# A change to a kernel

A Trainium2 kernel in Tile for eight cores. Each change is traced through the code before it is run; then its result is given, and at the end why.

## The inputs

From the reference program:

~~~python
kernel_name = 'mk_seq_postln_d1_jaxref_r4_2717a1'
~~~

The reference program's inputs, by name, type and shape, before any split over the cores:

~~~text
L0_attn_x: bfloat16 [16, 1024, 256]
L0_attn_Wq: bfloat16 [256, 256]
L0_attn_bq: bfloat16 [256]
L0_attn_Wk: bfloat16 [256, 256]
L0_attn_bk: bfloat16 [256]
L0_attn_Wv: bfloat16 [256, 256]
L0_attn_bv: bfloat16 [256]
L0_attn_Wo: bfloat16 [256, 256]
L0_attn_bo: bfloat16 [256]
L0_ffn_W1: bfloat16 [1024, 256]
L0_ffn_b1: bfloat16 [1024]
L0_ffn_W2: bfloat16 [256, 1024]
L0_ffn_b2: bfloat16 [256]
~~~

## The kernel

This version passes the check below. Lines that stand in the diff are not repeated here, as marked.

~~~python
import math
import numpy as np
import ml_dtypes
import concourse.bass as bass
from concourse import mybir
BF = mybir.dt.bfloat16
F32 = mybir.dt.float32
AF = mybir.ActivationFunctionType
OP = mybir.AluOpType
AX = mybir.AxisListType
PSUM = bass.MemoryType.PSUM
B, S, D, H, HD, DFF = 2, 1024, 256, 16, 16, 1024
EPS_LN = 1e-5
EPS_Q = 1e-5
ALPHA = 1.3
def input_shard_spec():
    return {"L0_attn_x": (("core_a", "core_b", "hbm"), None, None)}
def _tables():
    inv = 1.0 / 10000.0 ** (np.arange(0, HD, 2, dtype=np.float32) / HD)
    fr = np.outer(np.arange(S, dtype=np.float32), inv.astype(np.float32))
    cos, sin = np.cos(fr), np.sin(fr)
    j = (np.arange(128) % HD) // 2
# ... lines 23 to 48 stand in the diff
        const = es.enter_context(tc.tile_pool(name="const", bufs=1))
        big = es.enter_context(tc.tile_pool(name="big", bufs=1))
        work = es.enter_context(tc.tile_pool(name="work", bufs=2))
# ... lines 52 to 340 stand in the diff
            hT = work.tile([128, 8, 512], BF, name="hT", bufs=1)
            for f in range(8):
                ps = msb()
                for c in range(2):
# ... lines 345 to 367 stand in the diff
        def send(b, qc, ob):
            ev = work.tile([128, 8, 4, D], BF, name="ev", bufs=1)
            with tc.collective(replica_groups=[list(range(8))], shared_outs=[ev[:]], sems=1) as cc:
                (recv,) = cc.sems
# ... lines 372 to 423 stand in the diff
~~~

## The check

Each version is built for the chip and then run in the instruction-level simulator with its race detector on. The run must end, and the outputs must be finite and agree with the reference within bounds. A version can fail by a data race, a semaphore race, a deadlock, NaN or inf, wrong values, a read of memory that it has not written, or a refusal by the build. The simulator fills memory that was never written with NaN and refuses most reads of bytes that still belong to an earlier tile. Tile gives a tile its slot at its first write; tiles of one tag take their slots in the order in which the code first writes them, while other ready work may be reordered; a deadlock over slots is found when the kernel is built.

## Change 1, to the kernel above

~~~diff
--- before.py
+++ after.py
@@ -23,26 +23,33 @@
     sign = np.where(np.arange(128) % 2 == 0, -1.0, 1.0)
     ct = cos[:, j].T.astype(np.float32)
     st = (sin[:, j].T * sign[:, None]).astype(np.float32)
-    return np.ascontiguousarray(ct), np.ascontiguousarray(st)
+    tab = np.stack([ct.reshape(128, 2, 512), st.reshape(128, 2, 512)], axis=2)
+    return np.ascontiguousarray(tab.reshape(128, 2048))
+def _selectors():
+    p = np.arange(128)
+    r = p % 32
+    sel = np.zeros((128, 8 + 256), np.float32)
+    for par in range(2):
+        own = (r // 16) == par
+        slot = r == (16 if par == 0 else 0)
+        sel[:, par * 4 + 0] = own
+        sel[:, par * 4 + 1] = slot
+        sel[:, par * 4 + 2] = ~slot
+        for i in range(128):
+            if own[i]:
+                sel[i, 8 + par * 128 + (i // 32) * 32 + (16 if par == 0 else 0)] = -ALPHA / 256.0
+    return sel
 def kernel(tc, ins, outs):
     nc = tc.nc
     x_d = ins["L0_attn_x"]
     out_d = outs[0]
     bf = ml_dtypes.bfloat16
-    ct_np, st_np = _tables()
-    ident_np = np.eye(128, dtype=np.float32).astype(bf)
-    swap_np = np.zeros((128, 128), np.float32)
-    swap_np[np.arange(128) ^ 1, np.arange(128)] = 1.0
-    swap_np = swap_np.astype(bf)
-    hsel = np.zeros((128, 2, 16), np.float32)
-    for m in range(2):
-        for p in range(128):
-            hsel[p, m, m * 8 + p // 16] = -ALPHA / 256.0
-    ident_d = nc.inline_tensor(ident_np, name="c_ident")
-    swap_d = nc.inline_tensor(swap_np, name="c_swap")
-    cos_d = nc.inline_tensor(ct_np, name="c_cos")
-    sin_d = nc.inline_tensor(st_np, name="c_sin")
-    hsel_d = nc.inline_tensor(hsel.reshape(128, 32), name="c_hsel")
+    idm_np = np.zeros((128, 256), np.float32)
+    idm_np[:, 0:128] = np.eye(128)
+    idm_np[np.arange(128) ^ 1, 128 + np.arange(128)] = 1.0
+    idm_d = nc.inline_tensor(idm_np.astype(bf), name="c_idm")
+    tab_d = nc.inline_tensor(_tables(), name="c_tab")
+    sel_d = nc.inline_tensor(_selectors(), name="c_sel")
     import contextlib
     es = contextlib.ExitStack()
     with es:
@@ -52,289 +59,309 @@
         ptp = es.enter_context(tc.tile_pool(name="ptp", bufs=4))
         small = es.enter_context(tc.tile_pool(name="small", bufs=4))
         ps_s = es.enter_context(tc.tile_pool(name="ps_s", bufs=2, space=PSUM))
-        ps_o = es.enter_context(tc.tile_pool(name="ps_o", bufs=2, space=PSUM))
-        ps_m = es.enter_context(tc.tile_pool(name="ps_m", bufs=2, space=PSUM))
-        ident = const.tile([128, 128], BF, name="ident")
-        nc.sync.dma_start(out=ident[:], in_=ident_d[:, :])
-        xs = []
+        ps_o = es.enter_context(tc.tile_pool(name="ps_o", bufs=1, space=PSUM))
+        ps_m = es.enter_context(tc.tile_pool(name="ps_m", bufs=1, space=PSUM))
+        idm = const.tile([128, 2, 128], BF, name="idm")
+        nc.scalar.dma_start(out=idm[:], in_=idm_d[:, :].rearrange("p (r e) -> p r e", r=2))
+        ident, swap = idm[:, 0, :], idm[:, 1, :]
+        w_nat = {nm: work.tile([128, 2, D], BF, name=f"wn_{nm}", bufs=1) for nm in ("q", "k", "v", "o")}
+        def load_w(eng, nm):
+            eng.dma_start(out=w_nat[nm][:], in_=ins[f"L0_attn_W{nm}"][:, :].rearrange("(t p) d -> p t d", p=128))
+        xs = [[big.tile([128, 4, D], BF, name=f"xs{b}{n}") for n in range(2)] for b in range(B)]
+        def load_x(eng, b, n):
+            eng.dma_start(out=xs[b][n][:], in_=x_d[b, n * 512:(n + 1) * 512, :].rearrange("(t p) d -> p t d", p=128))
+        tab = [const.tile([128, 2, 512], F32, name=f"tab{n}") for n in range(2)]
+        bcol = const.tile([128, 3, 2], BF, name="bcol")
+        sel = const.tile([128, 8 + 256], F32, name="sel")
+        load_w(nc.sync, "k")
+        load_x(nc.sync, 0, 0)
+        load_w(nc.scalar, "q")
+        nc.scalar.dma_start(out=tab[0][:], in_=tab_d[:, 0:1024].rearrange("p (r s) -> p r s", r=2))
+        for i, nm in ((0, "q"), (1, "k")):
+            nc.gpsimd.dma_start(out=bcol[:, i, :], in_=ins[f"L0_attn_b{nm}"][:].rearrange("(m p) -> p m", p=128))
+        load_x(nc.sync, 0, 1)
+        nc.sync.dma_start(out=sel[:], in_=sel_d[:, :])
+        nc.sync.dma_start(out=tab[1][:], in_=tab_d[:, 1024:2048].rearrange("p (r s) -> p r s", r=2))
+        load_w(nc.sync, "v")
+        load_w(nc.sync, "o")
+        for n in range(2):
+            load_x(nc.sync, 1, n)
+        w1n = work.tile([128, 8, D], BF, name="w1n", bufs=1)
+        nc.sync.dma_start(out=w1n[:], in_=ins["L0_ffn_W1"][:, :].rearrange("(t p) d -> p t d", p=128))
+        w2n = work.tile([128, 2, DFF], BF, name="w2n", bufs=1)
+        nc.sync.dma_start(out=w2n[:], in_=ins["L0_ffn_W2"][:, :].rearrange("(t p) f -> p t f", p=128))
+        warm = const.tile([128, 1], F32, name="warm")
+        nc.vector.memset(warm[:], 0.0)
+        nc.scalar.activation(out=warm[:], in_=warm[:], func=AF.Exp)
+        ones_row = const.tile([1, 128], BF, name="ones_row")
+        nc.gpsimd.memset(ones_row[:], 1.0)
+        ones_sq = const.tile([128, 128], F32, name="ones_sq")
+        nc.gpsimd.memset(ones_sq[:], 1.0)
+        V, kT, qT, xT = [], [], [], []
         for b in range(B):
-            t = big.tile([128, 8, D], BF, name=f"xs{b}")
-            for hf in range(2):
-                eng = nc.sync if hf == 0 else nc.scalar
-                eng.dma_start(
-                    out=t[:, hf * 4:(hf + 1) * 4, :],
-                    in_=x_d[b, hf * 512:(hf + 1) * 512, :].rearrange("(t p) d -> p t d", p=128))
-            xs.append(t)
-            if b == 0:
-                w_nat = {}
-                for i, nm in enumerate(("q", "k", "v", "o")):
-                    w = work.tile([128, 2, D], BF, name=f"wn_{nm}", bufs=1)
-                    (nc.sync if i % 2 else nc.scalar).dma_start(
-                        out=w[:], in_=ins[f"L0_attn_W{nm}"][:, :].rearrange("(t p) d -> p t d", p=128))
-                    w_nat[nm] = w
-                swap = const.tile([128, 128], BF, name="swap")
-                nc.sync.dma_start(out=swap[:], in_=swap_d[:, :])
-                bcol = const.tile([128, 3, 2], BF, name="bcol")
-                for i, nm in enumerate(("q", "k", "v")):
-                    nc.gpsimd.dma_start(out=bcol[:, i, :], in_=ins[f"L0_attn_b{nm}"][:].rearrange("(m p) -> p m", p=128))
-                cos = const.tile([128, S], F32, name="cos")
-                nc.sync.dma_start(out=cos[:], in_=cos_d[:, :])
-                sin = const.tile([128, S], F32, name="sin")
-                nc.scalar.dma_start(out=sin[:], in_=sin_d[:, :])
-                hselt = const.tile([128, 2, 16], F32, name="hselt")
-                nc.gpsimd.dma_start(out=hselt[:], in_=hsel_d[:, :].rearrange("p (m h) -> p m h", m=2))
+            v_ = [big.tile([128, 2, H, HD + 1], BF, name=f"V{b}{t}") for t in range(4)]
+            for t in v_:
+                nc.gpsimd.memset(t[:, :, :, HD:HD + 1], 1.0)
+            V.append(v_)
+            kT.append([[big.tile([128, 512], BF, name=f"kT{b}{g}{n}") for n in range(2)] for g in range(4)])
+            qT.append([[big.tile([128, 512], BF, name=f"qT{b}{g}{n}") for n in range(2)] for g in range(4)])
+            xT.append([big.tile([128, 2, 512], BF, name=f"xT{b}{n}") for n in range(2)])
+        nc.gpsimd.dma_start(out=bcol[:, 2, :], in_=ins["L0_attn_bv"][:].rearrange("(m p) -> p m", p=128))
         b1c = const.tile([128, 8], BF, name="b1c")
         nc.gpsimd.dma_start(out=b1c[:], in_=ins["L0_ffn_b1"][:].rearrange("(m p) -> p m", p=128))
         rows = const.tile([1, 2, D], BF, name="rows")
         nc.gpsimd.dma_start(out=rows[:, 0, :], in_=ins["L0_attn_bo"][:].rearrange("(o d) -> o d", o=1))
         nc.gpsimd.dma_start(out=rows[:, 1, :], in_=ins["L0_ffn_b2"][:].rearrange("(o d) -> o d", o=1))
-        w1n = work.tile([128, 8, D], BF, name="w1n", bufs=1)
-        nc.sync.dma_start(out=w1n[:], in_=ins["L0_ffn_W1"][:, :].rearrange("(t p) d -> p t d", p=128))
-        w2n = work.tile([128, 2, DFF], BF, name="w2n", bufs=1)
-        nc.sync.dma_start(out=w2n[:], in_=ins["L0_ffn_W2"][:, :].rearrange("(t p) f -> p t f", p=128))
-        ones_row = const.tile([1, 128], BF, name="ones_row")
-        nc.gpsimd.memset(ones_row[:], 1.0)
-        ones_sq = const.tile([128, 128], F32, name="ones_sq")
-        nc.gpsimd.memset(ones_sq[:], 1.0)
-        epsln = const.tile([128, 1], F32, name="epsln")
-        nc.gpsimd.memset(epsln[:], EPS_LN)
-        warm = const.tile([128, 1], F32, name="warm")
-        nc.scalar.activation(out=warm[:], in_=epsln[:], func=AF.Exp)
-        kT, qT, V, xT = [], [], [], []
-        for b in range(B):
-            k_ = big.tile([128, 4, S], BF, name=f"kT{b}")
-            nc.gpsimd.memset(k_[:], 1.0)
-            kT.append(k_)
-            q_ = big.tile([128, 4, S], BF, name=f"qT{b}")
-            nc.gpsimd.memset(q_[:], 0.0)
-            qT.append(q_)
-            v_ = big.tile([128, 8, H, HD + 1], BF, name=f"V{b}")
-            nc.gpsimd.memset(v_[:], 1.0)
-            V.append(v_)
-            xT.append(big.tile([128, 2, S], BF, name=f"xT{b}"))
         def msb():
             return ps_m.tile([128, 512], F32, name="ms")
         def msbf(shape):
             return ps_m.tile(shape, BF, name="ms")
+        def pro():
+            return ps_s.tile([128, 3, 512], F32, name="sc")
         wT = {}
-        def prep_qk(nm):
+        for nm in ("q", "k"):
+            wT[nm] = [const.tile([128, 2, 2, 128], BF, name=f"wT_{nm}{m}") for m in range(2)]
+        def prep_qk(nm, m, early=False):
             w = w_nat[nm]
-            t = const.tile([128, 2, 2, D], BF, name=f"wT_{nm}")
-            ps = msbf([128, 2, 2, D])
-            for r, idm in enumerate((ident, swap)):
+            t = wT[nm][m]
+            ps = ps_s.tile([128, 3, 1024], BF, name="sc")[:, 0, 0:512] if early else msbf([128, 512])[:]
+            for r in range(2):
                 for c in range(2):
-                    for et in range(2):
-                        nc.tensor.transpose(ps[:, r, c, et * 128:(et + 1) * 128], w[:, et, c * 128:(c + 1) * 128], idm[:])
-            nc.vector.tensor_copy(out=t[:], in_=ps[:])
-            wT[nm] = t
-        def prep_plain(nm):
+                    o = (r * 2 + c) * 128
+                    nc.tensor.transpose(ps[:, o:o + 128], w[:, m, c * 128:(c + 1) * 128], idm[:, r, :])
+            dst = t[:].rearrange("p r c e -> p (r c e)")
+            if early:
+                nc.scalar.copy(out=dst, in_=ps)
+            else:
+                nc.vector.tensor_copy(out=dst, in_=ps)
+        def prep_plain(nm, eng=None):
             w = w_nat[nm]
             t = const.tile([128, 2, D], BF, name=f"wT_{nm}")
             ps = msbf([128, 2, D])
             for c in range(2):
                 for et in range(2):
-                    nc.tensor.transpose(ps[:, c, et * 128:(et + 1) * 128], w[:, et, c * 128:(c + 1) * 128], ident[:])
-            nc.vector.tensor_copy(out=t[:], in_=ps[:])
+                    nc.tensor.transpose(ps[:, c, et * 128:(et + 1) * 128], w[:, et, c * 128:(c + 1) * 128], ident)
+            if eng is nc.scalar:
+                nc.scalar.copy(out=t[:], in_=ps[:])
+            else:
+                nc.vector.tensor_copy(out=t[:], in_=ps[:])
             wT[nm] = t
-        def xt_piece(b, c):
-            ps = msbf([128, S])
-            for t in range(8):
-                nc.tensor.transpose(ps[:, t * 128:(t + 1) * 128], xs[b][:, t, c * 128:(c + 1) * 128], ident[:])
-            nc.vector.tensor_copy(out=xT[b][:, c, :], in_=ps[:])
+        def xt_piece(b, n, early=False):
+            ps = ps_s.tile([128, 3, 1024], BF, name="sc")[:, 0:2, 0:512] if early else msbf([128, 2, 512])[:]
+            for c in range(2):
+                for t in range(4):
+                    nc.tensor.transpose(ps[:, c, t * 128:(t + 1) * 128], xs[b][n][:, t, c * 128:(c + 1) * 128], ident)
+            if early:
+                nc.scalar.copy(out=xT[b][n][:, 0, :], in_=ps[:, 0, :])
+                nc.vector.tensor_copy(out=xT[b][n][:, 1, :], in_=ps[:, 1, :])
+            else:
+                nc.vector.tensor_copy(out=xT[b][n][:], in_=ps)
         bias2 = const.tile([128, 2, 2, 2], F32, name="bias2")
         def prep_bias():
             ps = msb()
-            for i in range(2):
-                for r, idm in enumerate((ident, swap)):
-                    o = (i * 2 + r) * 2
-                    nc.tensor.matmul(ps[:, o:o + 2], idm[:], bcol[:, i, :], start=True, stop=True)
-            nc.vector.tensor_copy(out=bias2[:].rearrange("p a b c -> p (a b c)"), in_=ps[:, 0:8])
+            for r in range(2):
+                nc.tensor.matmul(ps[:, r * 4:r * 4 + 4], idm[:, r, :], bcol[:, 0:2, :].rearrange("p i m -> p (i m)"), start=True, stop=True)
+            nc.vector.tensor_copy(out=bias2[:].rearrange("p i r m -> p r i m"), in_=ps[:, 0:8].rearrange("p (r i m) -> p r i m", r=2, i=2))
         bo_bc = const.tile([128, D], F32, name="bo_bc")
         b2_bc = const.tile([128, D], F32, name="b2_bc")
         def prep_rows():
             bvb = const.tile([128, 2, 128], BF, name="bvb")
             for c in range(2):
                 nc.gpsimd.tensor_copy(out=bvb[:, c, :], in_=bcol[:, 2, c:c + 1].to_broadcast([128, 128]))
+            yield
             ps = msb()
             for c in range(2):
                 nc.tensor.matmul(ps[:, 0:D], bvb[:, c, :], wT["o"][:, c, :], start=(c == 0), stop=False)
             nc.tensor.matmul(ps[:, 0:D], ones_row[:], rows[:, 0, :], start=False, stop=True)
             nc.vector.tensor_copy(out=bo_bc[:], in_=ps[:, 0:D])
+            yield
             ps = msb()
             nc.tensor.matmul(ps[:, 0:D], ones_row[:], rows[:, 1, :], start=True, stop=True)
             nc.vector.tensor_copy(out=b2_bc[:], in_=ps[:, 0:D])
+            yield
         comp = {}
-        def proj_piece(b, nm, m, n):
+        def proj(b, nm, m, n, early=False):
             i = 0 if nm == "q" else 1
-            if (b, nm, m) not in comp:
-                comp[(b, nm, m)] = work.tile([128, S], BF, name=f"cp_{nm}{m}")
-            cp = comp[(b, nm, m)]
-            sl = slice(n * 512, (n + 1) * 512)
+            cp = work.tile([128, 512], BF, name=f"cp_{nm}{m}{n}")
+            comp[(b, nm, m, n)] = cp
             ab = []
-            for r, tab in enumerate((cos, sin)):
-                ps = msb()
+            big_ps = pro() if early else None
+            for r in range(2):
+                ps = big_ps[:, r, :] if early else msb()[:]
                 for c in range(2):
-                    nc.tensor.matmul(ps[:], wT[nm][:, r, c, m * 128:(m + 1) * 128], xT[b][:, c, sl], start=(c == 0), stop=(c == 1))
+                    nc.tensor.matmul(ps, wT[nm][m][:, r, c, :], xT[b][n][:, c, :], start=(c == 0), stop=(c == 1))
                 t = work.tile([128, 512], F32, name=f"rope{r}")
-                nc.vector.scalar_tensor_tensor(out=t[:], in0=ps[:], scalar=bias2[:, i, r, m:m + 1], in1=tab[:, sl], op0=OP.add, op1=OP.mult)
+                nc.vector.scalar_tensor_tensor(out=t[:], in0=ps, scalar=bias2[:, i, r, m:m + 1], in1=tab[n][:, r, :], op0=OP.add, op1=OP.mult)
                 ab.append(t)
-            nc.gpsimd.tensor_tensor(out=cp[:, sl], in0=ab[0][:], in1=ab[1][:], op=OP.add)
-            dst = kT[b] if nm == "k" else qT[b]
-            for hh in range(8):
-                g, r4 = m * 2 + hh // 4, hh % 4
-                nc.sync.dma_start(out=dst[32 * r4:32 * r4 + 16, g, sl], in_=cp[hh * 16:hh * 16 + 16, sl])
+                if r == 0:
+                    yield
+            eng = nc.vector if early else nc.gpsimd
+            eng.tensor_tensor(out=cp[:], in0=ab[0][:], in1=ab[1][:], op=OP.add)
+            yield
+        def k_split(b, m, par, n):
+            nc.vector.tensor_scalar(out=kT[b][m * 2 + par][n][:], in0=comp[(b, "k", m, n)][:], scalar1=sel[:, par * 4:par * 4 + 1], scalar2=sel[:, par * 4 + 1:par * 4 + 2], op0=OP.mult, op1=OP.add)
         wsel = {}
         def wsel_piece(b, m):
             ks = small.tile([128, 1], F32, name="ks")
-            nc.vector.tensor_reduce(out=ks[:], in_=comp[(b, "k", m)][:, 0:256], axis=AX.X, op=OP.add, apply_absolute_value=True)
-            w = work.tile([128, 16], BF, name=f"wsel{m}")
-            nc.vector.tensor_scalar(out=w[:], in0=hselt[:, m, :], scalar1=ks[:], scalar2=None, op0=OP.mult)
+            nc.vector.tensor_reduce(out=ks[:], in_=comp[(b, "k", m, 0)][:, 0:256], axis=AX.X, op=OP.add, apply_absolute_value=True)
+            w = work.tile([128, 2, 128], BF, name=f"wsel{m}")
+            nc.vector.tensor_scalar(out=w[:].rearrange("p a e -> p (a e)"), in0=sel[:, 8:264], scalar1=ks[:], scalar2=None, op0=OP.mult)
             wsel[(b, m)] = w
-        def shift_piece(b, n):
-            sl = slice(n * 512, (n + 1) * 512)
+        absq = {}
+        def abs_piece(b, m, n):
+            aq = work.tile([128, 512], BF, name=f"aq{m}")
+            cq = comp[(b, "q", m, n)]
+            nc.vector.scalar_tensor_tensor(out=aq[:], in0=cq[:], scalar=-1.0, in1=cq[:], op0=OP.mult, op1=OP.max)
+            absq[(b, m, n)] = aq
+        def q_split(b, m, par, n, early=False):
+            ps = pro()[:, 0, :] if early else msb()[:]
+            nc.tensor.matmul(ps, wsel[(b, m)][:, par, :], absq[(b, m, n)][:], start=True, stop=True)
+            nc.vector.scalar_tensor_tensor(out=qT[b][m * 2 + par][n][:], in0=comp[(b, "q", m, n)][:], scalar=sel[:, par * 4 + 2:par * 4 + 3], in1=ps, op0=OP.mult, op1=OP.add)
+        def v_piece(b, t2):
             ps = msb()
-            for m in range(2):
-                aq = work.tile([128, 512], BF, name="aq")
-                cq = comp[(b, "q", m)][:, sl]
-                nc.vector.scalar_tensor_tensor(out=aq[:], in0=cq, scalar=-1.0, in1=cq, op0=OP.mult, op1=OP.max)
-                nc.tensor.matmul(ps[0:16, :], wsel[(b, m)][:], aq[:], start=(m == 0), stop=(m == 1))
-            sh = work.tile([16, 512], BF, name="sh")
-            nc.vector.tensor_copy(out=sh[:], in_=ps[0:16, :])
-            for h in range(H):
-                r = 32 * (h % 4) + 16
-                nc.sync.dma_start(out=qT[b][r:r + 1, h // 4, sl], in_=sh[h:h + 1, :])
-        def v_piece(b, t):
-            ps = msb()
-            for c in range(2):
-                nc.tensor.matmul(ps[:, 0:D], xT[b][:, c, t * 128:(t + 1) * 128], wT["v"][:, c, :], start=(c == 0), stop=(c == 1))
-            nc.vector.tensor_copy(out=V[b][:, t, :, 0:HD], in_=ps[:, 0:D].rearrange("p (h d) -> p h d", d=HD))
+            for u in range(2):
+                t = t2 * 2 + u
+                for c in range(2):
+                    nc.tensor.matmul(ps[:, u * D:(u + 1) * D], xT[b][t // 4][:, c, (t % 4) * 128:(t % 4 + 1) * 128], wT["v"][:, c, :], start=(c == 0), stop=(c == 1))
+            nc.vector.tensor_copy(out=V[b][t2][:, :, :, 0:HD], in_=ps[:].rearrange("p (u h d) -> p u h d", u=2, d=HD))
         w1T = const.tile([128, 2, DFF], BF, name="w1T")
         w2T = const.tile([128, 8, D], BF, name="w2T")
+        qw = {}
         def quant(src, n, nm):
-            s = small.tile([128, 1], F32, name="gs")
-            nc.vector.tensor_reduce(out=s[:], in_=src[:], axis=AX.XY, op=OP.add, apply_absolute_value=True)
+            s = small.tile([128, 2], F32, name="gs")
+            flat = src[:].rearrange("p a b -> p (a b)")
+            for hf in range(2):
+                nc.vector.tensor_reduce(out=s[:, hf:hf + 1], in_=flat[:, hf * 1024:(hf + 1) * 1024], axis=AX.X, op=OP.add, apply_absolute_value=True)
+                yield
             ps = msb()
-            nc.tensor.matmul(ps[:, 0:1], ones_sq[:], s[:], start=True, stop=True)
-            th = const.tile([128, 2], F32, name=f"th_{nm}")
-            nc.vector.tensor_scalar(out=th[:, 0:1], in0=ps[:, 0:1], scalar1=0.5 / n, scalar2=0.5 * EPS_Q, op0=OP.mult, op1=OP.add)
+            nc.tensor.matmul(ps[:, 0:2], ones_sq[:], s[:], start=True, stop=True)
+            th = const.tile([128, 4], F32, name=f"th_{nm}")
+            nc.vector.tensor_reduce(out=th[:, 2:3], in_=ps[:, 0:2], axis=AX.X, op=OP.add)
+            nc.vector.tensor_scalar(out=th[:, 0:1], in0=th[:, 2:3], scalar1=0.5 / n, scalar2=0.5 * EPS_Q, op0=OP.mult, op1=OP.add)
             nc.vector.tensor_scalar(out=th[:, 1:2], in0=th[:, 0:1], scalar1=-1.0, scalar2=None, op0=OP.mult)
-            neg = work.tile(list(src.shape), BF, name="qneg", bufs=1)
-            nc.gpsimd.tensor_scalar(out=neg[:], in0=src[:], scalar1=th[:, 1:2], scalar2=None, op0=OP.is_lt)
+            yield
+            neg = work.tile([128, 2048], BF, name="qneg", bufs=1)
             q = work.tile(list(src.shape), BF, name=f"qw_{nm}", bufs=1)
-            nc.gpsimd.tensor_scalar(out=q[:], in0=src[:], scalar1=th[:, 0:1], scalar2=None, op0=OP.is_gt)
-            nc.gpsimd.tensor_tensor(out=q[:], in0=q[:], in1=neg[:], op=OP.subtract)
-            return q
-        def w1_pieces():
-            q1 = quant(w1n, 1024.0 * 256.0, "w1")
-            yield
+            qf = q[:].rearrange("p a b -> p (a b)")
+            nc.vector.tensor_scalar(out=neg[:], in0=flat, scalar1=th[:, 1:2], scalar2=None, op0=OP.is_lt)
+            yield
+            nc.vector.tensor_scalar(out=qf, in0=flat, scalar1=th[:, 0:1], scalar2=None, op0=OP.is_gt)
+            yield
+            nc.gpsimd.tensor_tensor(out=qf, in0=qf, in1=neg[:], op=OP.subtract)
+            yield
+            qw[nm] = q
+        def late_prep():
+            prep_plain("o")
+            yield
+            yield from prep_rows()
+            yield from quant(w1n, 1024.0 * 256.0, "w1")
+            yield from quant(w2n, 1024.0 * 256.0, "w2")
             for c in range(2):
                 ps = msbf([128, DFF])
                 for t in range(8):
-                    nc.tensor.transpose(ps[:, t * 128:(t + 1) * 128], q1[:, t, c * 128:(c + 1) * 128], ident[:])
+                    nc.tensor.transpose(ps[:, t * 128:(t + 1) * 128], qw["w1"][:, t, c * 128:(c + 1) * 128], ident)
                 nc.vector.tensor_copy(out=w1T[:, c, :], in_=ps[:])
                 yield
-            q2 = quant(w2n, 1024.0 * 256.0, "w2")
-            yield
             for hf in range(2):
                 ps = msbf([128, 4, D])
                 for f in range(4):
                     for dt_ in range(2):
                         ft = hf * 4 + f
-                        nc.tensor.transpose(ps[:, f, dt_ * 128:(dt_ + 1) * 128], q2[:, dt_, ft * 128:(ft + 1) * 128], ident[:])
+                        nc.tensor.transpose(ps[:, f, dt_ * 128:(dt_ + 1) * 128], qw["w2"][:, dt_, ft * 128:(ft + 1) * 128], ident)
                 nc.vector.tensor_copy(out=w2T[:, hf * 4:(hf + 1) * 4, :], in_=ps[:])
                 yield
+        W = 3
+        units = [(b, qc, g, kt, j) for b in range(B) for qc in range(2) for g in range(4) for kt in range(8) for j in range(4)]
+        nsteps = (len(units) + W - 1) // W
+        per = len(units) // (4 * W)
         rden = const.tile([128, 16, 16], F32, name="rden")
-        o_t = {}
-        def attention(b, qc):
-            o = work.tile([128, 4, D], BF, name="o_t")
-            o_t[(b, qc)] = o
-            steps = [(g, kt, pr) for g in range(4) for kt in range(8) for pr in range(2)]
-            pts, acc = {}, {}
-            def scores(i):
-                g, kt, pr = steps[i]
-                ps = ps_s.tile([128, 2, 512], F32, name="sc")
-                for u in range(2):
-                    hh = pr * 2 + u
-                    r = slice(32 * hh, 32 * hh + 17)
-                    nc.tensor.matmul(ps[:, u, :], kT[b][r, g, kt * 128:(kt + 1) * 128], qT[b][r, g, qc * 512:(qc + 1) * 512], start=True, stop=True)
-                pt = ptp.tile([128, 2, 512], BF, name="pt")
-                nc.scalar.activation(out=pt[:], in_=ps[:], func=AF.Exp, scale=0.25)
-                pts[i] = pt
-            def pv(i):
-                g, kt, pr = steps[i]
-                pt = pts.pop(i)
-                first = kt == 0 and pr == 0
-                if first:
-                    acc[g] = (ps_o.tile([128, 4, 4, HD + 1], F32, name="acc"), [])
-                a, st = acc[g]
-                for u in range(2):
-                    hh = pr * 2 + u
-                    for qt in range(4):
-                        is_st = first and u == 0 and qt == 0
-                        ins_ = nc.tensor.matmul(
-                            a[:, qt, hh, :], pt[:, u, qt * 128:(qt + 1) * 128], V[b][:, kt, g * 4 + hh, :],
-                            start=is_st, stop=(kt == 7 and pr == 1 and u == 1 and qt == 3), skip_group_check=True)
-                        if is_st:
-                            st.append(ins_)
-                        elif kt == 0:
-                            tc.add_manual_dep(ins_.ins, st[0].ins.name, mybir.DependencyInfo(mybir.DependencyClass.NoSync, mybir.DependencyReason.DATA), reason="bank start")
-                if kt == 7 and pr == 1:
-                    r = rden[:, (b * 2 + qc) * 4 + g, :].rearrange("p (a c) -> p a c", a=4)
-                    nc.vector.reciprocal(out=r, in_=a[:, :, :, HD])
-                    nc.vector.tensor_tensor(
-                        out=o[:, :, g * 64:(g + 1) * 64].rearrange("p q (h d) -> p q h d", d=HD),
-                        in0=a[:, :, :, 0:HD], in1=r.unsqueeze(3).to_broadcast([128, 4, 4, HD]), op=OP.mult)
-            scores(0)
-            for i in range(len(steps)):
-                if i + 1 < len(steps):
-                    scores(i + 1)
-                pv(i)
-                yield
+        o_t, pts, acc = {}, {}, {}
+        def scores(i):
+            us = units[i * W:(i + 1) * W]
+            ps = ps_s.tile([128, W, 512], F32, name="sc")
+            for a, (b, qc, g, kt, j) in enumerate(us):
+                r = slice(32 * j, 32 * j + 32)
+                nc.tensor.matmul(ps[:, a, :], kT[b][g][kt // 4][r, (kt % 4) * 128:(kt % 4 + 1) * 128], qT[b][g][qc][r, :], start=True, stop=True)
+            pt = ptp.tile([128, W, 512], BF, name="pt")
+            nc.scalar.activation(out=pt[:, 0:len(us), :], in_=ps[:, 0:len(us), :], func=AF.Exp, scale=0.25)
+            for a, u in enumerate(us):
+                pts[u] = pt[:, a, :]
+        def pv(u):
+            b, qc, g, kt, j = u
+            pt = pts.pop(u)
+            first = kt == 0 and j == 0
+            if first:
+                acc[(b, qc, g)] = (ps_o.tile([128, 4, 4, HD + 1], F32, name="acc"), [])
+            a, st = acc[(b, qc, g)]
+            h = (g // 2) * 8 + 2 * j + g % 2
+            for qt in range(4):
+                is_st = first and qt == 0
+                ins_ = nc.tensor.matmul(
+                    a[:, qt, j, :], pt[:, qt * 128:(qt + 1) * 128], V[b][kt // 2][:, kt % 2, h, :],
+                    start=is_st, stop=(kt == 7 and j == 3 and qt == 3), skip_group_check=True)
+                if is_st:
+                    st.append(ins_)
+                elif kt == 0:
+                    tc.add_manual_dep(ins_.ins, st[0].ins.name, mybir.DependencyInfo(mybir.DependencyClass.NoSync, mybir.DependencyReason.DATA), reason="bank start")
+            if kt == 7 and j == 3:
+                if g == 0:
+                    o_t[(b, qc)] = work.tile([128, 4, D], BF, name="o_t")
+                o = o_t[(b, qc)]
+                r = rden[:, (b * 2 + qc) * 4 + g, :].rearrange("p (a c) -> p a c", a=4)
+                nc.vector.reciprocal(out=r, in_=a[:, :, :, HD])
+                ov = o[:].rearrange("p q (m j e d) -> p q m j e d", m=2, j=4, e=2)[:, :, g // 2, :, g % 2, :]
+                nc.vector.tensor_tensor(out=ov, in0=a[:, :, :, 0:HD], in1=r.unsqueeze(3).to_broadcast([128, 4, 4, HD]), op=OP.mult)
         def rstd_of(mv):
-            l = small.tile([128, 4], F32, name="lnv")
-            nc.scalar.activation(out=l[:], in_=mv[:, :, 1], func=AF.Ln, bias=epsln[:])
-            r = small.tile([128, 4], F32, name="rstd")
-            nc.scalar.activation(out=r[:], in_=l[:], func=AF.Exp, scale=-0.5)
+            r = small.tile([128, 2], F32, name="rstd")
+            nc.gpsimd.tensor_scalar(out=r[:], in0=mv[:, :, 1], scalar1=EPS_LN, scalar2=-0.5, op0=OP.add, op1=OP.pow)
             return r
-        obufs = []
         def tail(b, qc):
             o = o_t[(b, qc)]
+            x_ = xs[b][qc]
             xb = work.tile([128, 4, D], F32, name="xb", bufs=1)
             for qt in range(4):
-                nc.gpsimd.tensor_tensor(out=xb[:, qt, :], in0=xs[b][:, qc * 4 + qt, :], in1=bo_bc[:], op=OP.add)
+                nc.gpsimd.tensor_tensor(out=xb[:, qt, :], in0=x_[:, qt, :], in1=bo_bc[:], op=OP.add)
             ps = msbf([128, 2, 512])
             for qt in range(4):
                 for c in range(2):
-                    nc.tensor.transpose(ps[:, c, qt * 128:(qt + 1) * 128], o[:, qt, c * 128:(c + 1) * 128], ident[:])
-                if qt % 2:
-                    yield
+                    nc.tensor.transpose(ps[:, c, qt * 128:(qt + 1) * 128], o[:, qt, c * 128:(c + 1) * 128], ident)
             oT = work.tile([128, 2, 512], BF, name="oT")
             nc.vector.tensor_copy(out=oT[:], in_=ps[:])
             yield
-            t1 = work.tile([128, 4, D], F32, name="t1", bufs=1)
-            mv = small.tile([128, 4, 2], F32, name="mv")
-            for qt in range(4):
+            x1 = work.tile([128, 4, D], BF, name="x1")
+            xr = work.tile([128, 4, D], F32, name="xr", bufs=1)
+            pend = []
+            def norm(pair, t, mv, r, dst):
+                for u in range(2):
+                    nc.vector.tensor_scalar(out=dst[:, pair * 2 + u, :], in0=t[:, u, :], scalar1=mv[:, u, 0:1], scalar2=r[:, u:u + 1], op0=OP.subtract, op1=OP.mult)
+            def stats(ps, res, pair):
+                t = work.tile([128, 2, D], F32, name="t1")
+                nc.vector.tensor_tensor(out=t[:], in0=ps[:].rearrange("p (u d) -> p u d", u=2), in1=res[:, pair * 2:pair * 2 + 2, :], op=OP.add)
+                mv = small.tile([128, 2, 2], F32, name="mv")
+                for u in range(2):
+                    bs = small.tile([128, 6], F32, name="bs")
+                    nc.vector.bn_stats(out=bs[:], in_=t[:, u, :])
+                    nc.vector.bn_aggr(out=mv[:, u, :], in_=bs[:])
+                return t, mv, rstd_of(mv)
+            for pair in range(2):
                 ps = msb()
-                for c in range(2):
-                    nc.tensor.matmul(ps[:, 0:D], oT[:, c, qt * 128:(qt + 1) * 128], wT["o"][:, c, :], start=(c == 0), stop=(c == 1))
-                nc.vector.tensor_tensor(out=t1[:, qt, :], in0=ps[:, 0:D], in1=xb[:, qt, :], op=OP.add)
-                bs = small.tile([128, 6], F32, name="bs")
-                nc.vector.bn_stats(out=bs[:], in_=t1[:, qt, :])
-                nc.vector.bn_aggr(out=mv[:, qt, :], in_=bs[:])
-                yield
-            r = rstd_of(mv)
-            x1 = work.tile([128, 4, D], BF, name="x1")
-            for qt in range(4):
-                nc.vector.tensor_scalar(out=x1[:, qt, :], in0=t1[:, qt, :], scalar1=mv[:, qt, 0:1], scalar2=r[:, qt:qt + 1], op0=OP.subtract, op1=OP.mult)
-            xr = work.tile([128, 4, D], F32, name="xb", bufs=1)
-            for qt in range(4):
-                nc.gpsimd.tensor_tensor(out=xr[:, qt, :], in0=x1[:, qt, :], in1=b2_bc[:], op=OP.add)
+                for u in range(2):
+                    qt = pair * 2 + u
+                    for c in range(2):
+                        nc.tensor.matmul(ps[:, u * D:(u + 1) * D], oT[:, c, qt * 128:(qt + 1) * 128], wT["o"][:, c, :], start=(c == 0), stop=(c == 1))
+                pend.append((pair,) + stats(ps, xb, pair))
+                yield
+            for pair in range(2):
+                pr_, t, mv, r = pend[pair]
+                norm(pair, t, mv, r, x1)
+                for u in range(2):
+                    qt = pair * 2 + u
+                    nc.gpsimd.tensor_tensor(out=xr[:, qt, :], in0=x1[:, qt, :], in1=b2_bc[:], op=OP.add)
+                yield
             ps = msbf([128, 2, 512])
             for qt in range(4):
                 for c in range(2):
-                    nc.tensor.transpose(ps[:, c, qt * 128:(qt + 1) * 128], x1[:, qt, c * 128:(c + 1) * 128], ident[:])
-                if qt % 2:
-                    yield
+                    nc.tensor.transpose(ps[:, c, qt * 128:(qt + 1) * 128], x1[:, qt, c * 128:(c + 1) * 128], ident)
             x1T = work.tile([128, 2, 512], BF, name="x1T")
             nc.vector.tensor_copy(out=x1T[:], in_=ps[:])
             yield
@@ -345,23 +372,23 @@
                     nc.tensor.matmul(ps[:], w1T[:, c, f * 128:(f + 1) * 128], x1T[:, c, :], start=(c == 0), stop=(c == 1))
                 nc.vector.tensor_scalar(out=hT[:, f, :], in0=ps[:], scalar1=b1c[:, f:f + 1], scalar2=0.0, op0=OP.add, op1=OP.max)
                 yield
-            t2 = work.tile([128, 4, D], F32, name="t1", bufs=1)
-            mv2 = small.tile([128, 4, 2], F32, name="mv2")
-            for qt in range(4):
+            ob = work.tile([128, 4, D], BF, name="ob")
+            pend = []
+            for pair in range(2):
                 ps = msb()
-                for f in range(8):
-                    nc.tensor.matmul(ps[:, 0:D], hT[:, f, qt * 128:(qt + 1) * 128], w2T[:, f, :], start=(f == 0), stop=(f == 7))
-                    if f == 3:
-                        yield
-                nc.vector.tensor_tensor(out=t2[:, qt, :], in0=ps[:, 0:D], in1=xr[:, qt, :], op=OP.add)
-                bs = small.tile([128, 6], F32, name="bs2")
-                nc.vector.bn_stats(out=bs[:], in_=t2[:, qt, :])
-                nc.vector.bn_aggr(out=mv2[:, qt, :], in_=bs[:])
-                yield
-            r2 = rstd_of(mv2)
-            ob = work.tile([128, 4, D], BF, name="ob")
-            for qt in range(4):
-                nc.vector.tensor_scalar(out=ob[:, qt, :], in0=t2[:, qt, :], scalar1=mv2[:, qt, 0:1], scalar2=r2[:, qt:qt + 1], op0=OP.subtract, op1=OP.mult)
+                n = 0
+                for u in range(2):
+                    qt = pair * 2 + u
+                    for f in range(8):
+                        nc.tensor.matmul(ps[:, u * D:(u + 1) * D], hT[:, f, qt * 128:(qt + 1) * 128], w2T[:, f, :], start=(f == 0), stop=(f == 7))
+                        n += 1
+                        if n % 4 == 0 and n < 16:
+                            yield
+                pend.append((pair,) + stats(ps, xr, pair))
+                yield
+            for pair in range(2):
+                pr_, t, mv, r = pend[pair]
+                norm(pair, t, mv, r, ob)
             send(b, qc, ob)
             yield
         outv = out_d[:, :, :].rearrange("(r b) (c t p) d -> b c p r t d", b=2, c=2, p=128)
@@ -372,52 +399,110 @@
                 cc.remote_dma_broadcast_einops(ev[:].rearrange("p r t d -> p r (t d)"), ob[:].rearrange("p t d -> p (t d)"), remote_sem=recv, repeat="R p f -> S p R f")
                 cc.wait_inc(recv, 16, acquire=[ev[:]])
             for r in range(8):
-                nc.sync.dma_start(out=outv[b, qc][:, r], in_=ev[:, r, :, :])
-        def batch_pieces(b):
-            for c in range(2):
-                xt_piece(b, c)
-                yield
-            for m in range(2):
-                for nm in ("k", "q"):
-                    for n in range(2):
-                        proj_piece(b, nm, m, n)
-                        yield
-                wsel_piece(b, m)
-            for n in range(2):
-                shift_piece(b, n)
-                yield
-            for t in range(8):
-                v_piece(b, t)
-                yield
+                (nc.sync if r % 2 else nc.scalar if (b, qc) == (1, 1) else nc.sync).dma_start(out=outv[b, qc][:, r], in_=ev[:, r, :, :])
         def drain(gen):
             for _ in gen:
                 pass
-        def interleave(main, fills, every=1):
-            n = 0
-            for _ in main:
-                n += 1
-                if n % every == 0:
-                    while fills:
-                        try:
-                            next(fills[0])
-                            break
-                        except StopIteration:
-                            fills.pop(0)
-            for f in fills:
-                drain(f)
-        prep_qk("q")
-        prep_qk("k")
+        prep_qk("k", 0, early=True)
         prep_bias()
-        prep_plain("v")
-        drain(batch_pieces(0))
-        def late_prep():
-            prep_plain("o")
-            yield
-            prep_rows()
-            yield
-            yield from w1_pieces()
-        interleave(attention(0, 0), [late_prep(), batch_pieces(1)])
-        interleave(attention(0, 1), [tail(0, 0)])
-        interleave(attention(1, 0), [tail(0, 1)])
-        interleave(attention(1, 1), [tail(1, 0)])
+        prep_qk("q", 0, early=True)
+        xt_piece(0, 0, early=True)
+        drain(proj(0, "k", 0, 0, early=True))
+        drain(proj(0, "q", 0, 0, early=True))
+        k_split(0, 0, 0, 0)
+        wsel_piece(0, 0)
+        abs_piece(0, 0, 0)
+        q_split(0, 0, 0, 0, early=True)
+        xt_piece(0, 1, early=True)
+        prep_plain("v", nc.scalar)
+        drain(proj(0, "k", 0, 1, early=True))
+        k_split(0, 0, 0, 1)
+        v_piece(0, 0)
+        def rest0():
+            b = 0
+            v_piece(b, 1)
+            yield
+            k_split(b, 0, 1, 0)
+            k_split(b, 0, 1, 1)
+            v_piece(b, 2)
+            yield
+            q_split(b, 0, 1, 0)
+            yield
+            v_piece(b, 3)
+            yield
+            prep_qk("k", 1)
+            yield
+            yield from proj(b, "k", 1, 0)
+            prep_qk("q", 1)
+            wsel_piece(b, 1)
+            yield
+            yield from proj(b, "q", 1, 0)
+            abs_piece(b, 1, 0)
+            yield from proj(b, "k", 1, 1)
+            q_split(b, 1, 0, 0)
+            for n in range(2):
+                k_split(b, 1, 0, n)
+            yield
+            q_split(b, 1, 1, 0)
+            for n in range(2):
+                k_split(b, 1, 1, n)
+            yield
+            for m in range(2):
+                yield from proj(b, "q", m, 1)
+                abs_piece(b, m, 1)
+                for par in range(2):
+                    q_split(b, m, par, 1)
+                    yield
+        def batch(b):
+            for n in range(2):
+                xt_piece(b, n)
+                yield
+            for m in range(2):
+                yield from proj(b, "k", m, 0)
+                wsel_piece(b, m)
+                yield from proj(b, "k", m, 1)
+                for n in range(2):
+                    yield from proj(b, "q", m, n)
+                    abs_piece(b, m, n)
+                    k_split(b, m, 0, n)
+                    k_split(b, m, 1, n)
+                    for par in range(2):
+                        q_split(b, m, par, n)
+                        yield
+                    if m == 0:
+                        for t2 in range(2):
+                            v_piece(b, n * 2 + t2)
+                            yield
+        fills = [(0, lambda: rest0()), (0, lambda: late_prep()), (0, lambda: batch(1)),
+                 (per + 2, lambda: tail(0, 0)), (2 * per + 2, lambda: tail(0, 1)), (3 * per + 2, lambda: tail(1, 0))]
+        cur = [None]
+        def fill(i):
+            while True:
+                if cur[0] is None:
+                    if not fills or fills[0][0] > i:
+                        return
+                    cur[0] = fills.pop(0)[1]()
+                try:
+                    next(cur[0])
+                    return
+                except StopIteration:
+                    cur[0] = None
+        held = []
+        scores(0)
+        for i in range(nsteps):
+            if i + 1 < nsteps:
+                scores(i + 1)
+            if i > 0:
+                us = held + units[(i - 1) * W:i * W]
+                held = []
+                for n, u in enumerate(us):
+                    if u[3] == 0 and u[4] == 0 and n > 0:
+                        held = us[n:]
+                        break
+                    pv(u)
+            fill(i)
+        for u in held + units[(nsteps - 1) * W:]:
+            pv(u)
+        while cur[0] is not None or fills:
+            fill(10 ** 6)
         drain(tail(1, 1))
~~~

### Trace

1. Hunks in order.
   - Tables become one packed `c_tab`, plus selectors `c_sel` [128,264] and a packed identity/swap `c_idm`.
   - Pools: `ps_o` and `ps_m` drop to `bufs=1`, and `sc` grows to three banks.
   - `xs`, `kT`, `qT`, `xT`, `V`, `cp_*` and `wT_q/k` are split into smaller tiles.
   - The row-moving DMAs are replaced by `k_split`/`q_split`, with `wsel` [128,2,128] and `aq{m}`.
   - `quant` is cut into pieces. Attention becomes 512 units taken three at a time, with `held`.
   - `rstd_of` uses `pow` on GpSimd, and `tail` works in pairs with a new tag `xr`.
   - `hT`, `ob` and the second half of `tail` are re-paired.
   - Output DMAs of the last send are split over two queues, and a `fill` scheduler replaces `interleave`.

2. PSUM. `sc` is 3*512*4 = 6144 B, or three banks, times two. The early bf16 form [128,3,1024] has the same size. `acc` is 4*4*17*4 = 1088 B, one bank. The largest `ms` is 2048 B, one bank. The sum is 6+1+1 = 8 banks, exactly full.

3. Does one `ms` slot deadlock? Each generator copies its tile out before taking the next. `tail` yields inside a 16-matmul pair, but `fill` runs only one generator (`cur[0]`) at a time, and `scores`/`pv` never use `ms`. No cycle arises.

4. `acc` with one slot. Group starts are units 0, 32, 64 and so on. At i=11, `us` is units 30, 31, 32. Unit 32 has n=2, so it goes to `held`, after 31 has issued the reciprocal and multiply. At i=12 the list is 32, 33, 34, 35, and 32 has n=0. The write of the new `acc` follows the readers of the old one. For `pt`, scores(13) at i=12 makes tiles 10 to 13 live, four of `bufs=4`. Tile 10 is released by the pv of unit 32 in that same trip, before scores(14). The slots suffice.

5. Is every `kT`/`qT` tile written in program order before its `scores`? Before scores(s), s-1 fills have run.
   - g0 is made before the loop.
   - g1 starts at unit 32, step 10, after 9 fills. `rest0` gives both k halves at call 2 and q at call 3.
   - g2 starts at unit 64, step 21, after 20 fills. Its k and q are done at call 13, and g3's at call 14.
   - qc=1 starts at unit 128, step 42. `rest0` ends after 22 yields.

6. V. `pv` of kt=2 starts at unit 8, step 2, run at i=3, and `v_piece(0,1)` ran in fill 0. kt=4 is at i=6 against fill 1. kt=6 is at i=9 against fill 3. The ones column comes from the memset of `HD:HD + 1`, and columns 0:HD come from `v_piece`.

7. Batch 1. `late_prep` yields 1+3+6+6+2+2 = 20, in fills 22 to 41. `batch(1)` yields 2+16+12 = 30, in fills 42 to 71. Batch 1's first unit is 256, in step 85, with 84 fills done. `tail(0,0)` then starts at 72, past its limit of 44. Each tail has 23 yields, so the next starts at 95 and the third at its limit 128. `o_t` has two slots. The one for (1,0) is first written near i=96, and `tail(0,0)` made its transposes at 72. No missing producer.

8. Head mapping. With `own = (r // 16) == par`, partition 32j+16par+d belongs to head m*8+2j+par, and `pv` uses `(g // 2) * 8 + 2 * j + g % 2` with g=2m+par. The `k` tile is zero outside the head except 1 in the slot row. The `q` tile keeps the other head's rows, which meet zeros, and its slot row is 0 plus the shift from `wsel`. The output view `(m j e d)` matches. Values agree with a 17-row product. `tab[n]` reads columns n*1024 on, laid out as cos 512 then sin 512, as stacked.

9. Collisions and operands. The three score matmuls of a step use different row tiles but different banks, as the Trainium skill's PSUM page demands. The early ACT and DVE copies in `xt_piece` read different banks. GpSimd's new `pow` reads `mv` in SBUF. Each DVE `scalar_tensor_tensor` has at most one PSUM tensor. `v_piece` puts two finished groups in one bank, and the second start clears bits only, not data. These close.

10. SBUF is near the limit, so bytes are needed, with each tile rounded to 32 B per partition.
    - const: idm 512, tab 8192, bcol 32, sel 1056, warm 32, ones 256+512, b1c 32, rows 1024, wT q/k 4096, wT v/o 2048, bias2 32, bo/b2 2048, bvb 512, w1T/w2T 8192, th 64, rden 1024 = 29664.
    - big: xs 8192, V 8*1088 = 8704, kT 16384, qT 16384, xT 8192 = 57856.
    - work: weights 12288, cp 8*2*1024 = 16384, rope 8192, wsel 2048, aq 4096, qneg+qw 12288, o_t 4096, xb+xr 8192, oT 4096, x1 4096, t1 4096, x1T 4096, hT 8192, ob 4096, ev 16384 = 112640.
    - ptp: 4*3072 = 12288. small: five tags * 4 * 32 = 640.

11. The sum is 29664+57856+112640+12288+640 = 213088 B. The Trainium skill's SBUF page leaves 224-16, about 208 KiB, which is 212992 B. The total is 96 B above that. Without rounding the small tiles it would be 212592 B, 400 B below. The old version sums to roughly 202 thousand bytes. Growth comes mainly from `pt` (+4096), `xr` (+4096), the wider `wsel` and `sel`. All pools stay open together in one `ExitStack`, so nothing is shared between them.

12. Weighing. Order, slots, banks and mapping all close. The one open place is SBUF space, where the rounded sum passes the stated capacity by a hair. It would be met at build time, before any run, on every schedule. The forecast is a refusal for lack of space, held with little margin because the capacity is given only approximately. Should it fit, the riskiest access is `scores` reading batch 1's `kT`, closed by fill 71 preceding step 85.

Verdict before the run: the build refuses it (chance of passing: 48 in 100).

### Result

The version was refused by the build.

~~~text
AssertionError: tensor_scalar on nc.gpsimd: op0=add and op1=pow must each be one of bypass, add, subtract, mult, max, min, is_equal, is_gt, is_ge, is_le, is_lt, the Pool engine's TENSOR_SCALAR op set (neuron-cc: NCC_IXCG966 "Instruction engine check failed (Pool)"; a bit-vector op pair is a Vector-engine-only form there, NCC_IBIR766). not_equal and the bit-vector ops run on nc.vector.tensor_scalar; divide, pow, mod and abs_max on neither engine's tensor_scalar
~~~

## Trying a fix

The message refuses a `tensor_scalar` on `nc.gpsimd` with `op0=add` and `op1=pow`. Only the new line in `rstd_of` has that pair: it forms (variance + `EPS_LN`) to the power -0.5 for `tail`. The assertion names `pow` as absent from the Pool set and from the Vector engine's `tensor_scalar` too, so moving the line to `nc.vector` would not help. The removed code used `AF.Ln` and then `AF.Exp` with scale -0.5 on ScalarE. A repair has to supply the same inverse square root from supported operations. Since `epsln` is gone, GpSimd can keep the plain add, and both activations can run in place on `r`, which needs no new tile. The printed Pool calls elsewhere use supported operations, and no other printed line uses `pow`.

~~~diff
--- before.py
+++ after.py
@@ -314,5 +314,7 @@
         def rstd_of(mv):
             r = small.tile([128, 2], F32, name="rstd")
-            nc.gpsimd.tensor_scalar(out=r[:], in0=mv[:, :, 1], scalar1=EPS_LN, scalar2=-0.5, op0=OP.add, op1=OP.pow)
+            nc.gpsimd.tensor_scalar(out=r[:], in0=mv[:, :, 1], scalar1=EPS_LN, scalar2=None, op0=OP.add)
+            nc.scalar.activation(out=r[:], in_=r[:], func=AF.Ln)
+            nc.scalar.activation(out=r[:], in_=r[:], func=AF.Exp, scale=-0.5)
             return r
         def tail(b, qc):
~~~

The add is in the listed set, and exp(-0.5 ln(v + eps)) is the required power. Tile orders the three accesses to `r` as ordinary dependencies, and no slot or byte is added. The main risk is the fault this assertion may have hidden: step 11's total of 213088 B stays 96 B above 212992 B, so the build may next refuse the SBUF allocation. That leaves the outcome close to even. Chance of passing: 52 in 100.

The patched version was refused by the build.

~~~text
ValueError: Not enough space for pool "small" with 0.625 kb per partition, max_allocated=0 in MemoryType.SB. There was 0.375 kb per partition left
Pool allocated at kernel.py:60
~~~

### A second try, on top of the first

The first try removed the `pow` refusal. The fault it hid now shows: SBUF space, as step 11 suspected. The message says pool `small` needs 0.625 kb per partition, and 0.375 kb is left. That need is five tags (`ks`, `gs`, `rstd`, `mv`, `bs`), each of four 32-byte slots, 640 B against 384 B. The total of 213088 B therefore overshoots by 256 B, since `small` opens after `const`, `big`, `work` and `ptp` have taken their bytes. The change's growth in `pt`, `xr`, `sel` and `wsel` set it off. A repair must free at least 256 B. In `tail`, `oT` and `x1T` are both [128, 2, 512] bf16, each with two slots. The last readers of `oT` are issued before `x1T` is written, so one tag serves both and frees 4096 B, without undoing any line of the change.

~~~diff
--- before.py
+++ after.py
@@ -365,5 +365,5 @@
                 for c in range(2):
                     nc.tensor.transpose(ps[:, c, qt * 128:(qt + 1) * 128], x1[:, qt, c * 128:(c + 1) * 128], ident)
-            x1T = work.tile([128, 2, 512], BF, name="x1T")
+            x1T = work.tile([128, 2, 512], BF, name="oT")
             nc.vector.tensor_copy(out=x1T[:], in_=ps[:])
             yield
~~~

Space left before `small` rises from 384 to 4480 B, and 640 B are needed. Within one `tail`, `oT` and `x1T` take different slots of the pair. The next tail starts only after the last has been issued, so every reuse waits for earlier matmuls and no cycle over slots arises. PSUM fills all eight banks, which step 2 counted exactly. What remains is a hidden fault in the simulator run, a race or a wrong value. Chance of passing: 81 in 100.

The patched version passed the check.

The run confirms both patches together, neither timed nor run on a chip. They cure both refusals: supported operations form the same inverse square root, and `oT` and `x1T` share two slots instead of four. Given up is part of the change, the move of this step off ScalarE. Neither hunk was run to the end alone. The printed code shows no other place to mend.

## Why change 1 failed

The deciding rule is the build's own: each op of a Pool `tensor_scalar` must be in that instruction's set. Before the change, `AF.Ln` and `AF.Exp` on ScalarE did this work.

The second fault has its own rule: pools open together in one `ExitStack` must fit in SBUF side by side. Before the change, `pt`, `wsel` and the selector table were smaller and `xr` shared the one slot of tag `xb`, which left room for the last pool. Both refusals come at build time, on every schedule.

On a chip. The build refuses this version, so no program exists and nothing reaches a chip.

The trace in hindsight. The forecast of a refusal was right, but the first refusal had a cause that the trace missed. The one it named was real and stood behind it.

Step 9 is false in "These close". `mv` is in SBUF, as the step says, but only the memory was checked and not whether Pool's `tensor_scalar` takes `pow`.

Step 12 is false in "The one open place is SBUF space"; the op was open too.

The sum in steps 10 and 11 recounts to 213088 B, and the second run bears out the shortage. The build had 160 B less than the 212992 B that step 11 took: 213088 - 640 + 384 = 212832 B. The shortfall was 256 B, not 96 B. The patched version needs 208992 B by the same count.

The fill and yield counts of steps 4 to 7 recount correctly. Step 1 errs in a detail: it lists `hT` as re-paired, but the diff leaves the `hT` lines as they were.

To carry over. When a change moves arithmetic to a Pool `tensor_scalar`, check `op0` and `op1` each against the op set that the build allows for that instruction on that engine, as well as the operands' memory. When a byte count also lands above capacity, treat it as a second fault: the first refusal can hide it.
